# A change to a kernel

A Trainium2 kernel in raw Bass. Each change is traced through the code before it is run; then its result is given, and at the end why.

## The inputs

The reference program's inputs, by name, type and shape:

~~~text
x: float32 [4096, 512]
adj: int32 [4096, 4096]
nodemask: int32 [4096]
L0_gnn_h_target: float32 [4096, 512]
L0_gnn_ln1_scale: float32 [512]
L0_gnn_ln1_bias: float32 [512]
L0_gnn_Wq: float32 [512, 512]
L0_gnn_bq: float32 [512]
L0_gnn_Wk: float32 [512, 512]
L0_gnn_bk: float32 [512]
L0_gnn_Wv: float32 [512, 512]
L0_gnn_bv: float32 [512]
L0_gnn_Wo: float32 [512, 512]
L0_gnn_bo: float32 [512]
L0_gnn_ln2_scale: float32 [512]
L0_gnn_ln2_bias: float32 [512]
L0_gnn_W1: float32 [512, 2048]
L0_gnn_W2: float32 [2048, 512]
~~~

## The kernel

This version passes the check below. Parts that the changes do not touch are left out, as marked.

~~~python
from contextlib import ExitStack
import concourse.bass as bass
from concourse import mybir
ALU = mybir.AluOpType
ACT = mybir.ActivationFunctionType
AX_X = mybir.AxisListType.X
F32 = mybir.dt.float32
F32R = mybir.dt.float32r
BF16 = mybir.dt.bfloat16
I32 = mybir.dt.int32
U8 = mybir.dt.uint8
RMAX = bass.bass_isa.ReduceOp.max
P = 128
N = 4096
D = 512
H = 8
HD = D // H
F = 4 * D
KT = D // P
CH = 512
NC = N // CH
QT = CH // P
ST = N // P
PAIRS = H // 2
FT = F // P
EPS = 1e-5
NEG = -1e30
QSCALE = HD ** -0.5
BOUND_MAX = 40.0
NORM_SLACK = 1.05
CLAMP = 60.0
def start_holds(ready):
    def hold(eng, s, value):
        if isinstance(value, int):
            if value > 0:
                eng.wait_ge(s, value)
            return
        eng.compute_val(value)
        eng.wait_ge(ready, 16)
        eng.wait_ge(s, value)
    return hold
def project(nc, io, scr, keep):
    with ExitStack() as ctx:
        def sb(name, shape, dt):
            return ctx.enter_context(nc.sbuf_tensor(name, shape, dt))
        def ps(name, shape, dt):
            return ctx.enter_context(nc.psum_tensor(name, shape, dt))
        sem = nc.alloc_semaphore
        wk, wv, wq = (sb(n, [P, KT, D], F32) for n in ("wk", "wv", "wq"))
        scale_b, bias_b, bv_b = (sb(n, [P, D], F32) for n in ("ln1_scale_b", "ln1_bias_b", "bv_b"))
        bk_col, bq_col, bqs_col = (sb(n, [P, PAIRS], F32) for n in ("bk_col", "bq_col", "bqs_col"))
        nm_i = sb("nodemask_i", [P, ST], I32)
        nm = sb("nodemask_f", [P, ST], F32)
        ident = sb("ident", [P, P], F32)
        ident_h = sb("ident_h", [P, P], BF16)
        halves = sb("halves", [P, P], BF16)
        minus_half = sb("minus_half", [P, QT], F32)
        eps_t = sb("eps", [P, QT], F32)
        xin = [sb(f"xin{s}", [P, QT, D], F32) for s in range(2)]
        z = [sb(f"z{s}", [P, QT, D], F32) for s in range(2)]
        zt = [sb(f"zt{s}", [P, KT, CH], F32) for s in range(2)]
        stats = sb("stats", [P, 2, QT, 6], F32)
        mv = sb("mv", [P, 2, QT, 2], F32)
        var_e = sb("var_e", [P, 2, QT], F32)
        rstd = sb("rstd", [P, 2, QT], F32)
        rstd_m = sb("rstd_m", [P, 2, QT], F32)
        adj = sb("adj_rows", [P, 2, N], I32)
        edge = sb("edge", [P, 2, N], BF16)
        edge_any = sb("edge_any", [P, QT], F32)
        lone = sb("lone", [P, QT], F32)
        edge_t = sb("edge_t", [P, ST, CH], U8)
        kq = sb("kq", [P, 2, CH], F32)
        kq_hi = sb("kq_hi", [P, 2, CH], F32R)
        kq_lo = sb("kq_lo", [P, 2, CH], F32R)
        kq_sq = sb("kq_sq", [P, 2, CH], BF16)
        norm_max = sb("norm_max", [P, 2, 1], F32)
        norm_new = sb("norm_new", [P, 2], F32)
        vv = sb("vv", [P, 2, D], F32)
        v_sum = sb("v_sum", [P, D], F32)
        bnd = sb("bnd", [P, 4], F32)
        all_max = sb("all_max", [P, 2], F32)
        turn_ps = ps("turn_ps", [P, 2, KT, P], F32)
        proj_ps = ps("proj_ps", [P, 2, CH], F32)
        edge_ps = ps("edge_ps", [P, 2, 8, P], BF16)
        norm_ps = ps("norm_ps", [P, CH], F32)
        consts_in = sem("consts_in")
        x_in = [sem(f"x_in{s}") for s in range(2)]
        adj_in = [sem(f"adj_in{b}") for b in range(2)]
        ident_ok, ident_zero = sem("ident_ok"), sem("ident_zero")
        consts_ok, halves_ok = sem("consts_ok"), sem("halves_ok")
        stats_ok, mv_ok, var_ok, rstd_ok, z_step, z_ok = (sem(n) for n in (
            "stats_ok", "mv_ok", "var_ok", "rstd_ok", "z_step", "z_ok"))
        turned, zt_ok = sem("turned"), sem("zt_ok")
        proj_ok, kq_ok, v_ok, lo_ok = sem("proj_ok"), sem("kq_ok"), sem("v_ok"), sem("lo_ok")
        norm_ok, norm_read, norm_max_ok = sem("norm_ok"), sem("norm_read"), sem("norm_max_ok")
        sq_ok = sem("sq_ok")
        kq_out = [sem(f"kq_out{b}") for b in range(2)]
        v_out = [sem(f"v_out{b}") for b in range(2)]
        v_sum_ok = sem("v_sum_ok")
        ht_out = sem("ht_out")
        edge_ok, lone_ok, edge_turned, edge_t_ok, edge_out, lone_out = (sem(n) for n in (
            "edge_ok", "lone_ok", "edge_turned", "edge_t_ok", "edge_out", "lone_out"))
        v_sum_out = sem("v_sum_out")
        bnd_ok, red_ok, pool_ok = sem("bnd_ok"), sem("red_ok"), sem("pool_ok")
        x_rows = [io["x"].rearrange("(c q p) d -> c p q d", p=P, q=QT),
                  io["h_target"].rearrange("(c q p) d -> c p q d", p=P, q=QT)]
        adj_rows = io["adj"].rearrange("(b p) s -> b p s", p=P)
        ht_rows = scr["ht"].rearrange("(c q p) d -> c p q d", p=P, q=QT)
        v_rows = scr["v"].rearrange("(b p) d -> b p d", p=P)
        lone_rows = scr["lone"].rearrange("(c q p) -> c p q", p=P, q=QT)
        n_consts = 10
        def wait(eng, s, value):
            if not isinstance(value, int) or value > 0:
                eng.wait_ge(s, value)
        def over_chunks(eng, body):
            body(0)
            with eng.Fori(1, NC - 1) as c:
                body(c)
            body(NC - 1)
        block = ctx.enter_context(nc.Block())
        hold = start_holds(x_in[0])
        @block.sync
        def _(sp):
            def load_x(c, s):
                sp.dma_start(xin[s][:], x_rows[s][c]).then_inc(x_in[s], 16)
            def load_adj(b, slot):
                sp.dma_start(adj[:, slot, :], adj_rows[b]).then_inc(adj_in[slot], 16)
            load_x(0, 0)
            sp.dma_start(scale_b[:], io["ln1_scale"].partition_broadcast(P)).then_inc(consts_in, 16)
            sp.dma_start(bias_b[:], io["ln1_bias"].partition_broadcast(P)).then_inc(consts_in, 16)
            sp.dma_start(nm_i[:], io["nodemask"].rearrange("(t p) -> p t", p=P), allow_slow_non_contiguous=True).then_inc(consts_in, 16)
            sp.dma_start(bk_col[:], io["bk"].rearrange("(m p) -> p m", p=P), allow_slow_non_contiguous=True).then_inc(consts_in, 16)
            sp.dma_start(bq_col[:], io["bq"].rearrange("(m p) -> p m", p=P), allow_slow_non_contiguous=True).then_inc(consts_in, 16)
            sp.dma_start(bv_b[:], io["bv"].partition_broadcast(P)).then_inc(consts_in, 16)
            for t, w in ((wk, "Wk"), (wv, "Wv"), (wq, "Wq")):
                sp.dma_start(t[:], io[w].rearrange("(k p) n -> p k n", p=P)).then_inc(consts_in, 16)
            load_x(0, 1)
            load_adj(0, 0)
            load_adj(1, 1)
            def store_kq(c, i, side):
                b, m = i % 2, i % PAIRS
                hi, lo = (scr["k_hi"], scr["k_lo"]) if side == 0 else (scr["q_hi"], scr["q_lo"])
                hold(sp, lo_ok, 8 * c + i + 1)
                cols = bass.ts(c, CH)
                sp.dma_start(hi[m * P:(m + 1) * P, cols], kq_hi[:, b, :].bitcast(F32)).then_inc(kq_out[b], 16)
                sp.dma_start(lo[m * P:(m + 1) * P, cols], kq_lo[:, b, :].bitcast(F32)).then_inc(kq_out[b], 16)
            def body(c):
                more = not (isinstance(c, int) and c == NC - 1)
                if more:
                    hold(sp, z_ok, 8 * c + 4)
                    load_x(c + 1, 0)
                hold(sp, edge_ok, 4 * c + 1)
                load_adj(4 * c + 2, 0)
                for i in range(4):
                    store_kq(c, i, 0)
                hold(sp, edge_ok, 4 * c + 2)
                load_adj(4 * c + 3, 1)
                for q in range(QT):
                    hold(sp, v_ok, 4 * c + q + 1)
                    sp.dma_start(v_rows[4 * c + q], vv[:, q % 2, :]).then_inc(v_out[q % 2], 16)
                hold(sp, z_ok, 8 * c + 8)
                if more:
                    load_x(c + 1, 1)
                sp.dma_start(ht_rows[c], z[1][:]).then_inc(ht_out, 16)
                for i in range(4, 8):
                    store_kq(c, i, 1)
                if more:
                    hold(sp, edge_ok, 4 * c + 3)
                    load_adj(4 * c + 4, 0)
                hold(sp, edge_t_ok, 16 * c + 16)
                sp.dma_start(scr["edge_t"][c], edge_t[:]).then_inc(edge_out, 16)
                hold(sp, lone_ok, c + 1)
                sp.dma_start(lone_rows[c], lone[:], allow_slow_non_contiguous=True).then_inc(lone_out, 16)
                if more:
                    hold(sp, edge_ok, 4 * c + 4)
                    load_adj(4 * c + 5, 1)
            over_chunks(sp, body)
            hold(sp, v_sum_ok, N // P)
            sp.dma_start(scr["v_sum"], v_sum[:]).then_inc(v_sum_out, 16)
            for b in range(2):
                hold(sp, kq_out[b], 2 * 16 * 4 * NC)
                hold(sp, v_out[b], 16 * 2 * NC)
            for s in (ht_out, edge_out, lone_out):
                hold(sp, s, 16 * NC)
            hold(sp, v_sum_out, 16)
        @block.gpsimd
        def _(pool):
            for t in (ident, ident_h):
                pool.memset(t[:], 0.0).then_inc(ident_zero, 1)
            pool.memset(minus_half[:], -0.5).then_inc(ident_zero, 1)
            pool.memset(eps_t[:], EPS).then_inc(ident_zero, 1)
            pool.memset(v_sum[:], 0.0).then_inc(ident_zero, 1)
            pool.wait_ge(ident_zero, 5)
            for t in (ident, ident_h):
                pool.affine_select(out=t[:], in_=t[:], compare_op=ALU.not_equal, fill=1.0, base=0,
                                   pattern=[[-1, P]], channel_multiplier=1).then_inc(ident_ok, 1)
            def body(c):
                for s in range(2):
                    pool.wait_ge(mv_ok, 8 * c + 4 * s + 4)
                    pool.tensor_tensor(var_e[:, s, :], mv[:, s, :, 1], eps_t[:], ALU.add).then_inc(var_ok, 1)
                    pool.wait_ge(var_ok, 2 * c + s + 1)
                    pool.tensor_tensor(rstd[:, s, :], var_e[:, s, :], minus_half[:], ALU.pow).then_inc(rstd_ok, 1)
                    if s == 0:
                        continue
                    for q in range(QT):
                        pool.wait_ge(v_ok, 4 * c + q + 1)
                        wait(pool, v_sum_ok, 4 * c + q)
                        pool.tensor_tensor(v_sum[:], v_sum[:], vv[:, q % 2, :], ALU.add).then_inc(v_sum_ok, 1)
            over_chunks(pool, body)
            pool.wait_ge(norm_max_ok, 8 * NC)
            for s in range(2):
                pool.partition_all_reduce(all_max[:, s:s + 1], norm_max[:, s, :], P, RMAX).then_inc(pool_ok, 1)
        @block.scalar
        def _(act):
            def body(c):
                def turned_rows(s):
                    for q in range(QT):
                        n = 4 * s + q
                        act.wait_ge(turned, 8 * c + n + 1)
                        if q == 0:
                            wait(act, proj_ok, 12 * (c - 1) + (8 if s == 0 else 12))
                        act.copy(zt[s][:, :, q * P:(q + 1) * P], turn_ps[:, n % 2, :, :]).then_inc(zt_ok, 1)
                def keys_or_queries(s):
                    for m in range(PAIRS):
                        i = 4 * s + m
                        b = i % 2
                        act.wait_ge(proj_ok, 12 * c + (m if s == 0 else 8 + m) + 1)
                        wait(act, kq_out[b], 32 * (4 * c + i // 2))
                        bias = bk_col[:, m:m + 1] if s == 0 else bqs_col[:, m:m + 1]
                        scale = 1.0 if s == 0 else QSCALE
                        act.activation(kq[:, b, :], proj_ps[:, i % 2, :], ACT.Identity, bias=bias, scale=scale)
                        act.activation(kq_hi[:, b, :], proj_ps[:, i % 2, :], ACT.Identity, bias=bias,
                                       scale=scale).then_inc(kq_ok, 1)
                def mask_tiles(k):
                    for g in range(4):
                        n = 4 * k + g
                        act.wait_ge(edge_turned, 16 * c + n + 1)
                        if n == 0:
                            wait(act, edge_out, 16 * c)
                        act.copy(edge_t[:, 8 * g:8 * g + 8, k * P:(k + 1) * P],
                                 edge_ps[:, n % 2, :, :]).then_inc(edge_t_ok, 1)
# ... lines 242 to 254 left out
        def _(dve):
# ... lines 256 to 264 left out
            def body(c):
                def layer_norm(s):
                    dve.wait_ge(x_in[s], 16 * (c + 1))
                    for q in range(QT):
                        dve.bn_stats(stats[:, s, q, :], xin[s][:, q, :]).then_inc(stats_ok, 1)
                    for q in range(QT):
                        count = 8 * c + 4 * s + q + 1
                        dve.compute_val(count)
                        dve.wait_ge(consts_ok, 1)
                        dve.wait_ge(stats_ok, count)
                        dve.bn_aggr(mv[:, s, q, :], stats[:, s, q, :]).then_inc(mv_ok, 1)
                def scale_rows(s):
# ... lines 277 to 293 left out
                def edges(k):
                    b = k % 2
                    dve.wait_ge(adj_in[b], 16 * (2 * c + k // 2 + 1))
                    wait(dve, edge_turned, 4 * (4 * c + k - 1))
                    if k == 0:
                        wait(dve, lone_ok, c)
                    dve.tensor_scalar(edge[:, b, :], adj[:, b, :], 0, 0.0, ALU.not_equal, ALU.max,
                                      accum_out=edge_any[:, k:k + 1]).then_inc(edge_ok, 1)
                def split(s, m):
                    i = 4 * s + m
                    b = i % 2
                    dve.wait_ge(kq_ok, 8 * c + i + 1)
                    dve.tensor_tensor(kq_lo[:, b, :], kq[:, b, :], kq_hi[:, b, :].bitcast(F32),
                                      ALU.subtract).then_inc(lo_ok, 1)
                    wait(dve, norm_ok, 8 * c + i - 1)
                    dve.tensor_tensor(kq_sq[:, b, :], kq[:, b, :], kq[:, b, :], ALU.mult).then_inc(sq_ok, 1)
                    if i > 0 or not isinstance(c, int) or c > 0:
                        fold_norm(8 * c + i - 1, 0 if 1 <= i <= 4 else 1)
                def fold_norm(n, which):
                    dve.wait_ge(norm_ok, n + 1)
                    wait(dve, norm_max_ok, n)
                    dve.reduce_max(norm_new[:, which:which + 1], norm_ps[:], AX_X).then_inc(norm_read, 1)
                    dve.wait_ge(norm_read, n + 1)
                    dve.tensor_tensor(norm_max[:, which, :], norm_max[:, which, :],
                                      norm_new[:, which:which + 1], ALU.max).then_inc(norm_max_ok, 1)
# ... lines 319 to 346 left out
            dve.wait_ge(bnd_ok, 2)
            dve.tensor_scalar(keep["bounded_f"][:], keep["minus_bound"][0:1, 0:1], -BOUND_MAX, None,
                              ALU.is_ge).then_inc(bnd_ok, 1)
            dve.wait_ge(bnd_ok, 3)
# ... lines 351 to 355 left out
                def turn(s):
                    for q in range(QT):
                        n = 4 * s + q
                        pe.wait_ge(z_ok, 8 * c + n + 1)
                        wait(pe, zt_ok, 8 * c + n - 1)
                        for k in range(KT):
                            last = pe.transpose(turn_ps[:, n % 2, k, :], z[s][:, q, k * P:(k + 1) * P], ident[:])
                        last.then_inc(turned, 1)
# ... lines 364 to 379 left out
                def norms(n, b):
                    pe.wait_ge(sq_ok, n + 1)
                    wait(pe, norm_read, n)
                    pe.matmul(norm_ps[:], halves[:], kq_sq[:, b, :], start=True, stop=True).then_inc(norm_ok, 1)
                def values():
                    for q in range(QT):
                        if q < 2:
                            wait(pe, kq_ok, 8 * c + 3 + q)
                        else:
                            wait(pe, v_ok, 4 * c + q - 1)
                        for k in range(KT):
                            last = pe.matmul(proj_ps[:, q % 2, :], zt[0][:, k, q * P:(q + 1) * P], wv[:, k, :],
                                             start=(k == 0), stop=(k == KT - 1))
                        last.then_inc(proj_ok, 1)
                def turn_edges(k):
                    pe.wait_ge(edge_ok, 4 * c + k + 1)
                    for g in range(4):
                        n = 4 * k + g
                        wait(pe, edge_t_ok, 16 * c + n - 1)
                        for t in range(8):
                            at = (8 * g + t) * P
                            last = pe.transpose(edge_ps[:, n % 2, t, :], edge[:, k % 2, at:at + P], ident_h[:])
                        last.then_inc(edge_turned, 1)
# ... lines 403 to 417 left out
LAG = 3
PR = 8
GR = 4
def attend(nc, io, scr, keep):
    STEPS = PAIRS * NC
    with ExitStack() as ctx:
        def sb(name, shape, dt):
            return ctx.enter_context(nc.sbuf_tensor(name, shape, dt))
        def ps(name, shape, dt):
            return ctx.enter_context(nc.psum_tensor(name, shape, dt))
# ... lines 428 to 454 left out
        pl = ps("den", [P, CH], F32)
        consts_ok, pick_ok = sem("a_consts_ok"), sem("pick_ok")
        k_in = [sem(f"k_in{i}") for i in range(4)]
        v_in = [sem(f"v_in{i}") for i in range(4)]
# ... lines 459 to 465 left out
        cf = {n: sem(n) for n in (
            "cf_in", "cf_adj", "cf_rough", "cf_minus", "shift_out", "shift_in", "cf_shift", "cf_scores", "cf_exp",
            "cf_masked", "cf_step", "cf_den_sb", "cf_taken", "cf_den", "cf_rden", "cf_out", "pre_bias", "pre_added",
            "pre_max", "pre_top", "pre_clamped", "pre_pv", "pre_ctx")}
        (cf_in, cf_adj, cf_rough, cf_minus, shift_out, shift_in, cf_shift, cf_scores, cf_exp, cf_masked, cf_step,
         cf_den_sb, cf_taken, cf_den, cf_rden, cf_out, pre_bias, pre_added, pre_max, pre_top, pre_clamped, pre_pv,
         pre_ctx) = cf.values()
        qk = {n: scr[n].rearrange("(m h d) t -> m d h t", m=PAIRS, h=2) for n in ("k_hi", "k_lo", "q_hi", "q_lo")}
        v_rows = scr["v"].rearrange("(t p) (m c) -> m p t c", p=P, m=PAIRS)
        v_sums = scr["v_sum"].rearrange("p (m c) -> m p c", m=PAIRS)
        ctx_rows = scr["ctx"].rearrange("(m p) t -> m p t", p=P)
        lone_row = scr["lone"].rearrange("(c t) -> c t", t=CH)
        adj_blocks = io["adj"].rearrange("(b p) s -> b p s", p=P)
        shift_row = scr["shift"].rearrange("h q p -> h (q p)")
        shift_cols = scr["shift"].rearrange("h q p -> p h q")
        def wait(eng, s, value):
            if not isinstance(value, int) or value > 0:
                eng.wait_ge(s, value)
        def over_steps(eng, body):
            body(0, 0)
            body(1, 1)
            with eng.Fori(1, STEPS // 2) as i:
                body(2 * i, 0)
                body(2 * i + 1, 1)
        hold = start_holds(k_in[0])
        def load_k(sp, m, i):
            cols = slice(i * N // 4, (i + 1) * N // 4)
            sp.dma_start(k_st[0:HD, :, cols].bitcast(F32), qk["k_hi"][m][:, :, cols]).then_inc(k_in[i], 16)
            sp.dma_start(k_st[HD:P, :, cols].bitcast(F32), qk["k_lo"][m][:, :, cols]).then_inc(k_in[i], 16)
        def load_v(sp, m, i):
            t = slice(i * ST // 4, (i + 1) * ST // 4)
            sp.dma_start(v_sb[:, t, :], v_rows[m][:, t, :]).then_inc(v_in[i], 16)
        def load_q(sp, m, c, b):
            cols = bass.ts(c, CH)
            for t, top, low in ((q_a, "q_hi", "q_lo"), (q_b, "q_lo", "q_hi")):
                sp.dma_start(t[0:HD, b].bitcast(F32), qk[top][m][:, :, cols]).then_inc(q_in[b], 16)
                sp.dma_start(t[HD:P, b].bitcast(F32), qk[low][m][:, :, cols]).then_inc(q_in[b], 16)
        def load_edge(sp, c, b):
            sp.dma_start(edge[:, b], scr["edge_t"][c]).then_inc(edge_in[b], 16)
        def load_lone(sp, m, c, b):
            sp.dma_start(lone[:, b, :], lone_row[c].partition_broadcast(P)).then_inc(lone_in[b], 16)
            sp.dma_start(v_sum[:, b, :], v_sums[m]).then_inc(lone_in[b], 16)
        def bounded_sync(sp):
            for i in range(4):
                load_k(sp, 0, i)
                if i == 0:
                    load_q(sp, 0, 0, 0)
                    load_edge(sp, 0, 0)
                load_v(sp, 0, i)
            load_lone(sp, 0, 0, 0)
            def step(m, c, b):
                s = NC * m + c
                first = isinstance(s, int) and s == 0
                last = isinstance(s, int) and s == STEPS - 1
                ends_pair = isinstance(c, int) and c == NC - 1
                if not last:
                    nm, ncn = (m + 1, 0) if ends_pair else (m, c + 1)
                    hold(sp, scores_ok, ST * s)
                    load_q(sp, nm, ncn, 1 - b)
                    hold(sp, masked_ok, ST * s)
                    load_edge(sp, ncn, 1 - b)
                    hold(sp, step_ok, s)
                    load_lone(sp, nm, ncn, 1 - b)
                if not first:
                    pm, pc = (m - 1, NC - 1) if isinstance(c, int) and c == 0 else (m, c - 1)
                    hold(sp, ctx_ok, s)
                    sp.dma_start(ctx_rows[pm][:, bass.ts(pc, CH)], ctx_sb[:]).then_inc(ctx_out, 16)
                if ends_pair and not last:
                    for i in range(4):
                        hold(sp, scores_ok, ST * s + 8 * (i + 1))
                        load_k(sp, m + 1, i)
                        hold(sp, pv_ok, ST * s + 8 * (i + 1))
                        load_v(sp, m + 1, i)
            def pair(m):
                step(m, 0, 0)
                step(m, 1, 1)
                with sp.Fori(1, NC // 2 - 1) as i:
                    step(m, 2 * i, 0)
                    step(m, 2 * i + 1, 1)
                step(m, NC - 2, 0)
                step(m, NC - 1, 1)
            pair(0)
            with sp.Fori(1, PAIRS - 1) as m:
                pair(m)
            pair(PAIRS - 1)
            hold(sp, ctx_ok, STEPS)
            sp.dma_start(ctx_rows[PAIRS - 1][:, (NC - 1) * CH:], ctx_sb[:]).then_inc(ctx_out, 16)
            hold(sp, ctx_out, 16 * STEPS)
        def bounded_tensor(pe):
            def pv(s, b, j):
                pe.wait_ge(masked_ok, ST * s + j + 1)
                if j % 8 == 0:
                    pe.wait_ge(v_in[j // 8], 16 * (s // NC + 1))
                if j == 0:
                    wait(pe, out_copied, s)
                for h in range(2):
                    last = pe.matmul(po[h * HD:(h + 1) * HD, :], v_sb[:, j, h * HD:(h + 1) * HD],
                                     prob[:, j % PR, h, :], start=(j == 0), stop=False)
                last.then_inc(pv_ok, 1)
                if j % 4 == 3:
                    g = j // 4
                    pe.wait_ge(sums_ok, ST // 2 * s + 2 * g + 2)
                    if g == 0:
                        wait(pe, rden_ok, s)
                    for i in range(4):
                        last = pe.matmul(pl[32 * i:32 * i + 32, :], ones[:], psum2[:, (2 * g + i // 2) % GR, i % 2, :],
                                         start=(g == 0), stop=(g == ST // 4 - 1 and i > 1))
                    last.then_inc(den_ok, 1)
            def lone_tile(s, b):
                pe.wait_ge(lone_in[b], 32 * (s // 2 + 1))
                for h in range(2):
                    pe.matmul(po[h * HD:(h + 1) * HD, :], v_sum[:, b, h * HD:(h + 1) * HD], lone[:, b, :],
                              start=False, stop=True)
                for h in range(2):
                    last = pe.matmul(pl[32 * h:32 * h + 32, :], c32[:], lone[:, b, :], start=False, stop=True)
                last.then_inc(step_ok, 1)
            def whole_den(s):
                pe.wait_ge(den_copied, s + 1)
                pe.matmul(pl[:], pick[:], den_sb[:], start=True, stop=True).then_inc(den_whole, 1)
            def body(s, b):
                first = isinstance(s, int) and s == 0
                for j in range(ST):
                    if j == 0:
                        pe.wait_ge(q_in[b], 64 * (s // 2 + 1))
                    if j % 8 == 0:
                        pe.wait_ge(k_in[j // 8], 32 * (s // NC + 1))
                    wait(pe, exp_ok, ST * s + (j - 2 if j >= 2 else j - 1))
                    for h in range(2):
                        k_tile = k_st[:, h, j * P:(j + 1) * P]
                        pe.matmul(sc[:, j % 3, h, :], k_tile, q_a[:, b, h, :], start=True, stop=False)
                        last = pe.matmul(sc[:, j % 3, h, :], k_tile, q_b[:, b, h, :], start=False, stop=True)
                    last.then_inc(scores_ok, 1)
                    if j >= LAG:
                        pv(s, b, j - LAG)
                    elif not first:
                        pv(s - 1, 1 - b, ST + j - LAG)
                        if j == LAG - 1:
                            lone_tile(s - 1, 1 - b)
                    if j == LAG + 1 and not first:
                        whole_den(s - 1)
            over_steps(pe, body)
            for j in range(ST - LAG, ST):
                pv(STEPS - 1, 1, j)
            lone_tile(STEPS - 1, 1)
            whole_den(STEPS - 1)
        def bounded_scalar(act):
            def take(s):
                act.wait_ge(step_ok, s + 1)
                wait(act, den_whole, s)
                act.copy(den_sb[:], pl[:]).then_inc(den_copied, 1)
                wait(act, ctx_ok, s)
                act.copy(out_sb[:], po[:]).then_inc(out_copied, 1)
            def body(s, b):
                first = isinstance(s, int) and s == 0
                for j in range(ST):
                    act.wait_ge(scores_ok, ST * s + j + 1)
                    wait(act, pv_ok, ST * s + j - PR + 1)
                    wait(act, sums_ok, ST // 2 * s + (j - PR) // 2 + 1)
                    act.activation(prob[:, j % PR], sc[:, j % 3], ACT.Exp,
                                   bias=keep["minus_bound"][:, 0:1]).then_inc(exp_ok, 1)
                    if j == LAG - 1 and not first:
                        take(s - 1)
            over_steps(act, body)
            take(STEPS - 1)
        def bounded_vector(dve):
            def finish(s):
                dve.wait_ge(den_whole, s + 1)
                dve.reciprocal(rden[:], pl[:]).then_inc(rden_ok, 1)
                dve.wait_ge(rden_ok, s + 1)
                dve.wait_ge(out_copied, s + 1)
                wait(dve, ctx_out, 16 * s)
                dve.tensor_tensor(ctx_sb[:], out_sb[:], rden[:], ALU.mult).then_inc(ctx_ok, 1)
            def body(s, b):
                first = isinstance(s, int) and s == 0
                dve.wait_ge(edge_in[b], 16 * (s // 2 + 1))
                for j in range(ST):
                    dve.wait_ge(exp_ok, ST * s + j + 1)
                    dve.tensor_tensor(prob[:, j % PR], prob[:, j % PR],
                                      edge[:, b, j, :].unsqueeze(1).broadcast_to([P, 2, CH]),
                                      ALU.mult).then_inc(masked_ok, 1)
                    if j % 2 == 1:
                        r = j // 2
                        dve.wait_ge(masked_ok, ST * s + j + 1)
                        wait(dve, den_ok, ST // 4 * s + (r - GR) // 2 + 1)
                        dve.tensor_tensor(psum2[:, r % GR], prob[:, (j - 1) % PR], prob[:, j % PR],
                                          ALU.add).then_inc(sums_ok, 1)
                    if j == LAG + 2 and not first:
                        finish(s - 1)
            over_steps(dve, body)
            finish(STEPS - 1)
        def careful_sync(sp):
            with sp.Fori(0, PAIRS) as m:
                with sp.Fori(0, NC) as c:
                    s = NC * m + c
                    for half, part in ((slice(0, HD), "k_hi"), (slice(HD, P), "k_lo")):
                        sp.dma_start(k_st[half].bitcast(F32), qk[part][m]).then_inc(cf_in, 16)
                    for t, top, low in ((q_a, "q_hi", "q_lo"), (q_b, "q_lo", "q_hi")):
                        for half, part in ((slice(0, HD), top), (slice(HD, P), low)):
                            sp.dma_start(t[half, 0].bitcast(F32),
                                         qk[part][m][:, :, bass.ts(c, CH)]).then_inc(cf_in, 16)
                    sp.dma_start(v_sb[:], v_rows[m]).then_inc(cf_in, 16)
                    sp.dma_start(edge[:, 0], scr["edge_t"][c]).then_inc(cf_in, 16)
                    sp.dma_start(lone[:, 0, :], lone_row[c].partition_broadcast(P)).then_inc(cf_in, 16)
                    sp.dma_start(v_sum[:, 0, :], v_sums[m]).then_inc(cf_in, 16)
                    for q in range(QT):
                        hold(sp, pre_bias, QT * s + q + 1)
                        sp.dma_start(adj_rows, adj_blocks[QT * c + q]).then_inc(cf_adj, 16)
                    hold(sp, cf_minus, s + 1)
                    sp.dma_start(shift_cols, minus_max[:], allow_slow_non_contiguous=True).then_inc(shift_out, 16)
                    hold(sp, shift_out, 16 * s + 16)
                    sp.dma_start(psum2[:, 0], shift_row.partition_broadcast(P)).then_inc(shift_in, 16)
                    hold(sp, pre_ctx, s + 2)
                    sp.dma_start(ctx_rows[m][:, bass.ts(c, CH)], ctx_sb[:]).then_inc(cf_out, 16)
                    hold(sp, cf_out, 16 * s + 16)
        def careful_tensor(pe):
            with pe.Fori(0, STEPS) as s:
                pe.wait_ge(cf_in, 160 * s + 160)
                for q in range(QT):
                    for h in range(2):
                        for n in range(N // CH):
                            at = (2 * q + h) * (N // CH) + n
                            pe.wait_ge(pre_added, 64 * s + at + 1)
                            pe.matmul(sc[:, n % 2, 0, :], q_a[:, 0, h, q * P:(q + 1) * P],
                                      k_st[:, h, n * CH:(n + 1) * CH], start=True, stop=True).then_inc(cf_rough, 1)
                pe.wait_ge(cf_shift, s + 1)
                for j in range(ST):
                    pe.wait_ge(pre_clamped, ST * s + j + 1)
                    for h in range(2):
                        k_tile = k_st[:, h, j * P:(j + 1) * P]
                        pe.matmul(sc[:, 2, h, :], k_tile, q_a[:, 0, h, :], start=True, stop=False)
                        pe.matmul(sc[:, 2, h, :], k_tile, q_b[:, 0, h, :], start=False, stop=False)
                        last = pe.matmul(sc[:, 2, h, :], spread[:], shift[:, h, :], start=False, stop=True)
                    last.then_inc(cf_scores, 1)
                    pe.wait_ge(cf_masked, ST * s + j + 1)
                    for h in range(2):
                        i = h + 2 * (j % 2)
                        pe.matmul(po[h * HD:(h + 1) * HD, :], v_sb[:, j, h * HD:(h + 1) * HD], prob[:, 0, h, :],
                                  start=(j == 0), stop=False)
                        last = pe.matmul(pl[32 * i:32 * i + 32, :], ones[:], prob[:, 0, h, :],
                                         start=(j < 2), stop=(j == ST - 1))
                    last.then_inc(pre_pv, 1)
                for h in range(2):
                    pe.matmul(po[h * HD:(h + 1) * HD, :], v_sum[:, 0, h * HD:(h + 1) * HD], lone[:, 0, :],
                              start=False, stop=True)
                    last = pe.matmul(pl[32 * h:32 * h + 32, :], c32[:], lone[:, 0, :], start=False, stop=True)
                last.then_inc(cf_step, 1)
                pe.wait_ge(cf_taken, s + 1)
                pe.matmul(pl[:], pick[:], den_sb[:], start=True, stop=True).then_inc(cf_den, 1)
        def careful_scalar(act):
            with act.Fori(0, STEPS) as s:
                for j in range(ST):
                    act.wait_ge(pre_clamped, ST * s + j + 2)
                    act.activation(prob[:, 0], prob[:, 0], ACT.Exp).then_inc(cf_exp, 1)
                act.wait_ge(cf_step, s + 1)
                act.copy(den_sb[:], pl[:]).then_inc(cf_den_sb, 1)
                act.copy(out_sb[:], po[:]).then_inc(cf_taken, 1)
        def careful_vector(dve):
            for t, count in ((pre_bias, 1), (pre_added, 2), (pre_max, 1), (pre_top, 1), (pre_clamped, 1), (pre_pv, 1),
                             (pre_ctx, 1)):
                dve.sem_inc(t, count)
            with dve.Fori(0, STEPS) as s:
                for q in range(QT):
                    dve.wait_ge(cf_adj, 16 * QT * s + 16 * q + 16)
                    dve.wait_ge(pre_added, 64 * s + 16 * q + 2)
                    dve.tensor_scalar(bias[:], adj_rows, 0, NEG, ALU.is_equal, ALU.mult).then_inc(pre_bias, 1)
                    dve.wait_ge(pre_bias, QT * s + q + 2)
                    for h in range(2):
                        i = 2 * q + h
                        for n in range(N // CH):
                            at = i * (N // CH) + n
                            dve.wait_ge(cf_rough, 64 * s + at + 1)
                            dve.wait_ge(pre_max, 64 * s + at + 1)
                            dve.tensor_tensor(psum2[:, 1, 0, :], sc[:, n % 2, 0, :], bias[:, n * CH:(n + 1) * CH],
                                              ALU.add).then_inc(pre_added, 1)
                            dve.wait_ge(pre_added, 64 * s + at + 3)
                            if n == 0:
                                dve.wait_ge(pre_top, 8 * s + i + 1)
                            dve.reduce_max(part_max[:, n:n + 1], psum2[:, 1, 0, :], AX_X).then_inc(pre_max, 1)
                        dve.wait_ge(pre_max, 64 * s + 8 * i + 9)
                        dve.reduce_max(top[:, h, q:q + 1], part_max[:], AX_X).then_inc(pre_top, 1)
                dve.wait_ge(pre_top, 8 * s + 9)
                dve.tensor_scalar(minus_max[:], top[:], -1.0, None, ALU.mult).then_inc(cf_minus, 1)
                dve.wait_ge(shift_in, 16 * s + 16)
                dve.tensor_copy(shift[:], psum2[:, 0]).then_inc(cf_shift, 1)
                for j in range(ST):
                    dve.wait_ge(cf_scores, ST * s + j + 1)
                    dve.wait_ge(pre_pv, ST * s + j + 1)
                    dve.tensor_scalar(prob[:, 0], sc[:, 2], CLAMP, None, ALU.min).then_inc(pre_clamped, 1)
                    dve.wait_ge(cf_exp, ST * s + j + 1)
                    dve.tensor_tensor(prob[:, 0], prob[:, 0],
                                      edge[:, 0, j, :].unsqueeze(1).broadcast_to([P, 2, CH]),
                                      ALU.mult).then_inc(cf_masked, 1)
                dve.wait_ge(cf_den, s + 1)
                dve.reciprocal(rden[:], pl[:]).then_inc(cf_rden, 1)
                dve.wait_ge(cf_rden, s + 1)
                dve.tensor_tensor(ctx_sb[:], out_sb[:], rden[:], ALU.mult).then_inc(pre_ctx, 1)
        def branch(eng, bounded, careful):
            flag = eng.value_load(keep["bounded_i"][0:1, 0:1], min_val=0, max_val=1)
            with eng.If(flag > 0):
                bounded(eng)
            with eng.Else():
                careful(eng)
        block = ctx.enter_context(nc.Block())
        @block.sync
        def _(sp):
            branch(sp, bounded_sync, careful_sync)
        @block.gpsimd
        def _(pool):
            pool.memset(ones[:], 1.0).then_inc(consts_ok, 1)
            pool.memset(c32[:], float(N // P)).then_inc(consts_ok, 1)
        @block.scalar
        def _(act):
            branch(act, bounded_scalar, careful_scalar)
        @block.vector
        def _(dve):
            dve.memset(ones_sq[:], 1.0 / P).then_inc(pick_ok, 1)
            dve.wait_ge(pick_ok, 1)
            dve.tensor_copy(spread[:], ones_sq[:]).then_inc(pick_ok, 1)
            dve.memset(pick[:], 0.0).then_inc(pick_ok, 1)
            dve.wait_ge(pick_ok, 3)
            for i in range(4):
                h = i % 2
                dve.memset(pick[32 * i:32 * i + 1, h * HD:(h + 1) * HD], 1.0).then_inc(pick_ok, 1)
            branch(dve, bounded_vector, careful_vector)
        @block.tensor
        def _(pe):
            pe.wait_ge(consts_ok, 2)
            pe.wait_ge(pick_ok, 7)
            branch(pe, bounded_tensor, careful_tensor)
def feed(nc, io, scr, keep):
    with ExitStack() as ctx:
        def sb(name, shape, dt):
            return ctx.enter_context(nc.sbuf_tensor(name, shape, dt))
        def ps(name, shape, dt):
            return ctx.enter_context(nc.psum_tensor(name, shape, dt))
        sem = nc.alloc_semaphore
        wo = sb("wo", [P, KT, D], F32)
        w1 = sb("w1", [P, KT, F], F32)
        w2 = sb("w2", [P, FT, D], F32)
        bo_b, scale_b, bias_b = (sb(n, [P, D], F32) for n in ("bo_b", "ln2_scale_b", "ln2_bias_b"))
        nm_i = sb("nodemask2_i", [P, ST], I32)
        nm = sb("nodemask2_f", [P, ST], F32)
        ident = sb("ident2", [P, P], F32)
        minus_half = sb("minus_half2", [P, QT], F32)
        eps_t = sb("eps2", [P, QT], F32)
        ctxt = sb("ctx_in", [P, KT, CH], F32)
        ht = sb("ht_in", [P, QT, D], F32)
        xr = sb("x_in", [P, QT, D], F32)
        h2 = sb("h2", [P, 2, QT, D], F32)
        h2t = sb("h2t", [P, KT, CH], F32)
        g = sb("gelu_t", [P, FT, CH], F32)
        y = sb("y", [P, QT, D], F32)
        stats = sb("stats2", [P, 2, QT, 6], F32)
        mv = sb("mv2", [P, 2, QT, 2], F32)
        var_e = sb("var_e2", [P, 2, QT], F32)
        rstd = sb("rstd2", [P, 2, QT], F32)
        rstd_m = sb("rstd_m2", [P, QT], F32)
        attn_ps = ps("attn_ps", [P, 2, D], F32)
        turn_ps = ps("turn2_ps", [P, 2, KT, P], F32)
        up_ps = ps("up_ps", [P, 2, CH], F32)
        down_ps = ps("down_ps", [P, 2, D], F32)
        consts_in, w1_in, w2_in = sem("f_consts_in"), sem("w1_in"), sem("w2_in")
        ctx_in, ht_in, xr_in = sem("ctx_in"), sem("ht_in"), sem("xr_in")
        ident_zero, ident_ok, consts_ok = sem("f_ident_zero"), sem("f_ident_ok"), sem("f_consts_ok")
        attn_ok, h1_step, h1_ok, h2_step, h2_ok = (sem(n) for n in ("attn_ok", "h1_step", "h1_ok", "h2_step", "h2_ok"))
        stats_ok, mv_ok, var_ok, rstd_ok = (sem("f_" + n) for n in ("stats_ok", "mv_ok", "var_ok", "rstd_ok"))
        turned, h2t_ok, up_ok, gelu_ok, down_ok = (sem(n) for n in ("f_turned", "h2t_ok", "up_ok", "gelu_ok", "down_ok"))
        y_step, y_ok, out_ok, out_done = (sem(n) for n in ("y_step", "y_ok", "out_ok", "out_done"))
        x_rows = io["x"].rearrange("(c q p) d -> c p q d", p=P, q=QT)
        ht_rows = scr["ht"].rearrange("(c q p) d -> c p q d", p=P, q=QT)
        out_rows = io["out"].rearrange("(c q p) d -> c p q d", p=P, q=QT)
        ctx_rows = scr["ctx"].rearrange("(k p) t -> p k t", p=P)
        def wait(eng, s, value):
            if not isinstance(value, int) or value > 0:
                eng.wait_ge(s, value)
        def is_last(c):
            return isinstance(c, int) and c == NC - 1
        def over_chunks(eng, body):
            body(0, 0)
            body(1, 1)
            with eng.Fori(1, NC // 2 - 1) as i:
                body(2 * i, 0)
                body(2 * i + 1, 1)
            body(NC - 2, 0)
            body(NC - 1, 1)
        def order_h1(c):
            return 0 if isinstance(c, int) and c == 0 else 2 * c - 1
        def order_y(c):
            return 2 * NC - 1 if is_last(c) else 2 * c + 2
        block = ctx.enter_context(nc.Block())
        hold = start_holds(ctx_in)
        @block.sync
        def _(sp):
            def load(c):
                sp.dma_start(ctxt[:], ctx_rows[:, :, bass.ts(c, CH)]).then_inc(ctx_in, 16)
            def load_ht(c):
                sp.dma_start(ht[:], ht_rows[c]).then_inc(ht_in, 16)
            load(0)
            sp.dma_start(wo[:], io["Wo"].rearrange("(k p) n -> p k n", p=P)).then_inc(consts_in, 16)
            load_ht(0)
            sp.dma_start(bo_b[:], io["bo"].partition_broadcast(P)).then_inc(consts_in, 16)
            sp.dma_start(scale_b[:], io["ln2_scale"].partition_broadcast(P)).then_inc(consts_in, 16)
            sp.dma_start(bias_b[:], io["ln2_bias"].partition_broadcast(P)).then_inc(consts_in, 16)
            sp.dma_start(nm_i[:], io["nodemask"].rearrange("(t p) -> p t", p=P), allow_slow_non_contiguous=True).then_inc(consts_in, 16)
# ... lines 870 to 872 left out
            def body(c, b):
                if not is_last(c):
                    hold(sp, attn_ok, 4 * c + 4)
                    load(c + 1)
                    hold(sp, h1_ok, 4 * c + 4)
                    load_ht(c + 1)
                hold(sp, out_ok, 4 * c + 4)
                sp.dma_start(out_rows[c], y[:]).then_inc(out_done, 16)
                if not is_last(c):
                    load_x(c + 1)
            def load_x(c):
                sp.dma_start(xr[:], x_rows[c]).then_inc(xr_in, 16)
# ... lines 885 to 894 left out
            def inverse_std(n, which):
                pool.wait_ge(mv_ok, 4 * n + 4)
                pool.tensor_tensor(var_e[:, which, :], mv[:, which, :, 1], eps_t[:], ALU.add).then_inc(var_ok, 1)
                pool.wait_ge(var_ok, n + 1)
                pool.tensor_tensor(rstd[:, which, :], var_e[:, which, :], minus_half[:], ALU.pow).then_inc(rstd_ok, 1)
            inverse_std(0, 0)
            def body(c, b):
                if not is_last(c):
                    inverse_std(order_h1(c + 1), 0)
                inverse_std(order_y(c), 1)
# ... lines 905 to 907 left out
            def body(c, b):
                for q in range(QT):
                    act.wait_ge(turned, 4 * c + q + 1)
                    if q == 0:
                        wait(act, up_ok, FT * c)
                    act.copy(h2t[:, :, q * P:(q + 1) * P], turn_ps[:, q % 2, :, :]).then_inc(h2t_ok, 1)
                for f in range(FT):
                    act.wait_ge(up_ok, FT * c + f + 1)
                    if f == 0:
                        wait(act, down_ok, 4 * c)
                    act.activation(g[:, f, :], up_ps[:, f % 2, :], ACT.Gelu_apprx_tanh).then_inc(gelu_ok, 1)
            over_chunks(act, body)
        @block.vector
        def _(dve):
# ... lines 922 to 924 left out
            def norm_h1(c, b):
# ... lines 926 to 937 left out
                for q in range(QT):
                    count = 4 * n + q + 1
                    dve.compute_val(count)
                    dve.wait_ge(consts_ok, 1)
                    dve.wait_ge(stats_ok, count)
                    dve.bn_aggr(mv[:, 0, q, :], stats[:, 0, q, :]).then_inc(mv_ok, 1)
                dve.wait_ge(rstd_ok, n + 1)
# ... lines 945 to 956 left out
            def norm_y(c, b):
# ... lines 958 to 960 left out
                for q in range(QT):
# ... lines 962 to 966 left out
                    dve.bn_stats(stats[:, 1, q, :], y[:, q, :]).then_inc(stats_ok, 1)
                    count = 4 * n + q + 1
                    dve.compute_val(count)
                    dve.wait_ge(consts_ok, 1)
                    dve.wait_ge(stats_ok, count)
                    dve.bn_aggr(mv[:, 1, q, :], stats[:, 1, q, :]).then_inc(mv_ok, 1)
                dve.wait_ge(rstd_ok, n + 1)
# ... lines 974 to 977 left out
            def body(c, b):
                if not is_last(c):
                    norm_h1(c + 1, 1 - b)
                norm_y(c, b)
# ... lines 982 to 984 left out
            def attn(c):
                pe.wait_ge(ctx_in, 16 * (c + 1))
                for q in range(QT):
                    wait(pe, h1_step, 4 * c + q - 1)
                    for k in range(KT):
                        last = pe.matmul(attn_ps[:, q % 2, :], ctxt[:, k, q * P:(q + 1) * P], wo[:, k, :],
                                         start=(k == 0), stop=(k == KT - 1))
                    last.then_inc(attn_ok, 1)
# ... lines 993 to 1021 left out
def program(nc, io):
    def scratch(name, shape, dt=F32):
        return nc.dram_tensor(name, shape, dt, kind="Internal").ap()
# ... lines 1025 to 1031 left out
    with ExitStack() as ctx:
        keep = {"minus_bound": ctx.enter_context(nc.sbuf_tensor("minus_bound", [P, 1], F32)),
                "bounded_f": ctx.enter_context(nc.sbuf_tensor("bounded_f", [1, 1], F32)),
                "bounded_i": ctx.enter_context(nc.sbuf_tensor("bounded_i", [1, 1], I32))}
# ... lines 1036 to 1038 left out
_INS = ["x", "adj", "nodemask", "h_target", "ln1_scale", "ln1_bias", "Wq", "bq", "Wk", "bk", "Wv", "bv",
        "Wo", "bo", "ln2_scale", "ln2_bias", "W1", "W2"]
def kernel(**inputs):
# ... lines 1042 to 1046 left out
    for name in _INS:
        a = np.ascontiguousarray(inputs.get(name, inputs.get("L0_gnn_" + name)))
        arrays["in_" + name] = a
        io[name] = nc.dram_tensor("in_" + name, a.shape, mybir.dt.from_np(a.dtype), kind="ExternalInput").ap()
    io["out"] = nc.dram_tensor("out", (N, D), F32, kind="ExternalOutput").ap()
# ... lines 1052 to 1054 left out
~~~

## The check

Each version is built for the chip and then run in the instruction-level simulator with its race detector on. The run must end, and the outputs must be finite and agree with the reference within bounds. A version can fail by a data race, a semaphore race, a deadlock, NaN or inf, wrong values, a read of memory that it has not written, or a refusal by the build. The simulator fills memory that was never written with NaN and refuses most reads of bytes that still belong to an earlier tile. The race detector takes semaphore waits and drains, with what follows from them, as order. Queue order serves between TensorE's matmuls and transposes, except in the row-tile case below; on another engine it does not order a compute instruction's write after an earlier compute instruction's read, whatever the distance. It also counts as data races, when nothing orders them, two engines on one PSUM bank and 32-partition quadrant, reads included; two matmuls from different row tiles of one tiling mode into one bank and quadrant; and two Pool instructions in which different Q7 cores both read or both write the same 16 partitions, the cores being counted from each operand's start partition. A wait on an engine's compute instruction covers its earlier compute instructions. Most reads of SBUF or PSUM bytes last written under another tensor's name are refused, padding included.

## Change 1, to the kernel above

~~~diff
--- before.py
+++ after.py
@@ -26,7 +26,7 @@
 EPS = 1e-5
 NEG = -1e30
 QSCALE = HD ** -0.5
-BOUND_MAX = 40.0
+BOUND_MAX = 0.0
 NORM_SLACK = 1.05
 CLAMP = 60.0
 def start_holds(ready):
@@ -653,6 +653,7 @@
                         finish(s - 1)
             over_steps(dve, body)
             finish(STEPS - 1)
+        hold_cf = start_holds(cf_in)
         def careful_sync(sp):
             with sp.Fori(0, PAIRS) as m:
                 with sp.Fori(0, NC) as c:
@@ -668,15 +669,15 @@
                     sp.dma_start(lone[:, 0, :], lone_row[c].partition_broadcast(P)).then_inc(cf_in, 16)
                     sp.dma_start(v_sum[:, 0, :], v_sums[m]).then_inc(cf_in, 16)
                     for q in range(QT):
-                        hold(sp, pre_bias, QT * s + q + 1)
+                        hold_cf(sp, pre_bias, QT * s + q + 1)
                         sp.dma_start(adj_rows, adj_blocks[QT * c + q]).then_inc(cf_adj, 16)
-                    hold(sp, cf_minus, s + 1)
+                    hold_cf(sp, cf_minus, s + 1)
                     sp.dma_start(shift_cols, minus_max[:], allow_slow_non_contiguous=True).then_inc(shift_out, 16)
-                    hold(sp, shift_out, 16 * s + 16)
+                    hold_cf(sp, shift_out, 16 * s + 16)
                     sp.dma_start(psum2[:, 0], shift_row.partition_broadcast(P)).then_inc(shift_in, 16)
-                    hold(sp, pre_ctx, s + 2)
+                    hold_cf(sp, pre_ctx, s + 2)
                     sp.dma_start(ctx_rows[m][:, bass.ts(c, CH)], ctx_sb[:]).then_inc(cf_out, 16)
-                    hold(sp, cf_out, 16 * s + 16)
+                    hold_cf(sp, cf_out, 16 * s + 16)
         def careful_tensor(pe):
             with pe.Fori(0, STEPS) as s:
                 pe.wait_ge(cf_in, 160 * s + 160)
~~~

### Trace

1. The diff, hunk by hunk.
 - Hunk 1: `BOUND_MAX` goes from 40.0 to 0.0. It is used in the `tensor_scalar` that fills `keep["bounded_f"]`.
 - Hunk 2: `hold_cf = start_holds(cf_in)` is added in `attend`. It allocates nothing.
 - Hunk 3: in `careful_sync`, five `hold(sp, ...)` calls become `hold_cf(sp, ...)`. They wait on `pre_bias`, `cf_minus`, `shift_out`, `pre_ctx` and `cf_out`.

2. Hunk 1: which branch runs now? The flag is `minus_bound >= -BOUND_MAX`, here `minus_bound >= -0.0`. `minus_bound` is the negated bound on the scores; the lines that form it are left out, but the bound comes from `norm_max`, maxima of the norms in `norm_ps`. With ordinary inputs it is positive, so the flag is 0 and `eng.If(flag > 0)` falls to `Else`. SP, ACT, DVE and PE all read the same `bounded_i`, so all four take the `careful_*` functions. Those bodies now decide the result.

3. Hunk 2: name and scope. `cf_in` is unpacked from `cf.values()` in the order of the name tuple, so `cf_in` is the semaphore of that name. `hold_cf` is defined before `careful_sync` is called from `branch`. This place is sound.

4. Hunk 3: does the old deadlock go away? `hold` waited on `k_in[0]`, which only `load_k` in `bounded_sync` raises. In the careful branch it stays 0, so a non-integer hold would never return. `cf_in` is raised by the careful loads, and `s = NC * m + c` is a loop value, so each `hold_cf` does `compute_val`, `wait_ge(cf_in, 16)`, `wait_ge(s, value)`. Ten loads precede the first hold: two of `k_st`, four of q, then `v_sb`, `edge`, `lone`, `v_sum`. That is 160 counts, so 16 is reached and no hang arises here.

5. Which increments meet `wait_ge(cf_in, 16)`? At m=0, c=0 the ten DMAs have been issued one after another, each with `.then_inc(cf_in, 16)`, with no wait among them. The very next wait on SP is `hold_cf(sp, pre_bias, 1)`, whose first part is `cf_in >= 16`. The value 16 may come wholly from the first `k_st` load, wholly from the `v_sum` load, or from a mixture of single engine increments of several. The Trainium skill's DMA page states that completion is not FIFO per issuing engine, and that two DMAs in flight sharing one semaphore let a lower wait pass through the other's early increments. SP queue order therefore does not select one increment.

6. Does something earlier on SP order those increments before the wait? The only SP instructions since the branch are the ten loads. PE's `pe.wait_ge(cf_in, 160 * s + 160)` asks for all of them, but SP learns nothing of PE before this wait. Nothing closes the question: this is a wait that different increments can meet.

7. Contrast with the other uses of `start_holds`.
 - `project` uses `x_in[0]`, which has a single load in flight at first.
 - `feed` uses `ctx_in`, with one DMA per `load`.
 - In `bounded_sync`, `k_in[0]` gets two increments, but the first non-integer hold is at c=2. Before it, `hold(sp, scores_ok, 32)` at step 1 has followed PE's `k_in[0] >= 32`, so both increments are already ordered before the wait for 16.

 Only the new one waits for a part of a group in flight.

8. Does the ambiguous wait let data be read early? The data consumers do not rely on it. PE waits for 160 before using `k_st`, `q_a` and `v_sb`. DVE uses `edge` after `cf_scores`, which follows that PE wait. So the values are not harmed; the fault would be one of semaphores alone. At s=1 the count is at least 160 and the wait for 16 is already met.

9. Rough scores, the first handshakes. The `sem_inc` calls seed `pre_added` with 2 and `pre_bias`, `pre_max`, `pre_top`, `pre_clamped`, `pre_pv`, `pre_ctx` with 1. PE at at=0 and 1 needs `pre_added` 1 and 2, met by the seed. At at=2 it needs 3, so add 0 has finished reading `sc[:, 0, 0, :]`. At at=63 it needs 64, so adds through 61 are done. `bias` at q=1 needs `pre_added >= 18`, that is 16 adds, so its earlier readers have ended. SP's reload of `adj_rows` at q=1 waits for `pre_bias >= 2`, the tensor_scalar of q=0. `psum2[:, 1, 0, :]` is rewritten only after `pre_max` shows the previous maximum done. These are ordered.

10. Shift and second pass. `minus_max` goes out after `cf_minus`, is read back after `shift_out`, and DVE waits for `shift_in`. For j=0, PE writes `sc[:, 2]` after `pre_clamped >= 1`; for j=31 after 32, when clamp 30 is done. ACT's exp needs j + 2, DVE's mask needs `cf_exp`, PE's products need `cf_masked`, and the next clamp needs `pre_pv`. `pl` and `po` are read by ACT after `cf_step`, and PE rewrites `pl` after `cf_taken`. DVE's reciprocal follows `cf_den`. No two engines meet in one bank.

11. Wrap-around at s=1 and s=63. The loads into `k_st`, q, `v_sb` and `edge` come after `pre_ctx >= s + 2` and `cf_out`, and DVE's `pre_ctx` follows `cf_den`, hence PE's whole step. `ctx_sb` is rewritten after DVE has waited for a `cf_adj` load which SP issued past `cf_out`. `pre_pv` is raised by DVE once and then by PE, but PE's first increment follows `cf_masked`, so the two are ordered.

12. Arithmetic. Lone rows have a maximum near -1e30; the shifted score is clamped to 60, multiplied by edge 0, and the lone term supplies the sum and denominator. Lines 428 to 454 and 459 to 465, with the dtypes of `prob`, `psum2` and `adj_rows`, are left out, so precision and aliasing cannot be closed here.

13. Weighing. The careful branch's data handshakes hold on the printed lines. The unclosed place is `wait_ge(cf_in, 16)`, already at the first `hold_cf`, with ten unordered DMAs each able to fill the count, on every schedule. The forecast is a semaphore race, met before any score is computed; the remaining doubt is whether the detector counts a wait whose result no reader uses, in which case the version would probably pass.

Verdict before the run: it fails with a semaphore race (chance of passing: 27 in 100).

### Result

The version failed with a semaphore race.

~~~text
SemaphoreRace: SP (I-3041) waits for semaphore $170 cf_in >= 16, which can be met by SP (I-3008) (incremented it to 16) and also by SP (I-3031) (incremented it to 160): on hardware the wait may pass after either.
~~~

## Trying a fix

Step 5 of the trace found this fault. The message's `cf_in >= 16` is the first part of `hold_cf`; I-3008, reaching 16, and I-3031, reaching 160, mark the ends of ten unordered loads on SP. A repair must stop waiting for part of that group: the plain `wait` does.

~~~diff
--- before.py
+++ after.py
@@ -654,5 +654,5 @@
             over_steps(dve, body)
             finish(STEPS - 1)
-        hold_cf = start_holds(cf_in)
+        hold_cf = wait
         def careful_sync(sp):
             with sp.Fori(0, PAIRS) as m:
~~~

`wait` in `attend` waits only on the semaphore passed to it, so `cf_in >= 16` disappears while the five handshakes keep their counts. PE's wait for all 160 counts still guards the loads. `pre_bias`, `cf_minus`, `shift_out`, `pre_ctx` and `cf_out` each advance in an ordered chain. The remaining risks are direct waits on SP with computed values, untried here, and a fault of the careful branch in left-out buffers or in its numbers. A pass is likelier than not. Chance of passing: 70 in 100.

The patched version passed the check.

The run confirms that the five handshakes suffice without the `cf_in` wait, though nothing ran on a chip. This cures the fault by removing that wait, and gives up `compute_val` and the readiness wait. "must stop waiting for part of that group" is too strong: waiting for all 160 before it would also serve.

## Why change 1 failed

The deciding rule, for DMA increments: unless increments already ordered before the wait meet it, one that the wait did not count is safe only if ordered after the wait or after the increments it counted. The message and the Trainium skill's DMA page support it. Before the change the branch taken held on `k_in[0]`, whose increments were already ordered before its first computed hold. On a chip the wait could pass after any mixture of loads, but nothing on SP relied on it for data.

The trace in hindsight. The forecast was right. Step 5 decided it, with step 6 excluding any earlier ordering on SP. Recounting steps 7 to 11 gives the same wait values, among them 32 for the step-1 `scores_ok` hold and 18 for the q=1 `bias` wait. Step 11 is wrong in one number: `STEPS = PAIRS * NC` is 4 times 8, or 32, so the last step is s=31; its ordering argument does not depend on that. The result settles step 13's doubt: the detector counts the wait although no reader of data depends on it. Step 2 rested on left-out lines for the bound's sign; an SP instruction waiting on `cf_in` at run time shows that the careful branch ran. Step 12 left precision and aliasing open; the patched version, which keeps `BOUND_MAX = 0.0`, shows no fault there in the simulator.

To carry over. When a helper's readiness wait is pointed at another semaphore, count the increments in flight at its first use: a wait for 16 on a semaphore shared by several unordered DMAs is ambiguous unless their increments are already ordered before it, while the full total or a value fixed by an ordered increment is not.
